# A change to a kernel

A Trainium2 kernel in raw Bass. Each change is traced through the code before it is run; then its result is given, and at the end why.

## The inputs

The reference program's inputs, by name, type and shape:

~~~text
x: float32 [6250, 128]
src: int32 [100000]
dst: int32 [100000]
edge_attr_16: float32 [100000, 16]
edge_attr_64: float32 [100000, 64]
edge_type_16: int32 [100000]
edge_weight: float32 [100000]
node_vec: float32 [6250]
L0_gnn_W_rel: float32 [3, 16, 128, 128]
L0_gnn_b_rel: float32 [3, 128]
L0_gnn_W_loop: float32 [3, 128, 128]
L0_gnn_W_gat: float32 [3, 128, 128]
L0_gnn_attn_l: float32 [3, 4, 32]
L0_gnn_attn_r: float32 [3, 4, 32]
L0_gnn_b_gat: float32 [3, 128]
L0_gnn_W_fuse: float32 [256, 128]
L0_gnn_b_fuse: float32 [128]
L0_gnn_W_gate: float32 [129, 128]
L0_gnn_b_gate: float32 [128]
L1_gnn_W1: float32 [128, 128]
L1_gnn_b1: float32 [128]
L1_gnn_g1: float32 [128]
L1_gnn_bt1: float32 [128]
L1_gnn_We1: float32 [256, 128]
L1_gnn_be1: float32 [128]
L1_gnn_We2: float32 [128, 1]
L1_gnn_be2: float32 [1]
L1_gnn_Wn1: float32 [128, 128]
L1_gnn_bn1: float32 [128]
L1_gnn_Wn2: float32 [128, 1]
L1_gnn_bn2: float32 [1]
L1_gnn_Wg: float32 [256, 128]
L1_gnn_bg: float32 [128]
L1_gnn_g2: float32 [128]
L1_gnn_bt2: float32 [128]
L2_gnn_W_lin: float32 [128, 128]
L2_gnn_W_edge: float32 [128, 16]
L2_gnn_att_src: float32 [1, 4, 32]
L2_gnn_att_dst: float32 [1, 4, 32]
L2_gnn_att_edge: float32 [1, 4, 32]
L2_gnn_bias: float32 [128]
L2_gnn_ln_gamma: float32 [128]
L2_gnn_ln_beta: float32 [128]
L3_gnn_Wt: float32 [1, 64]
L3_gnn_bt: float32 [64]
L3_gnn_Wq1: float32 [128, 128]
L3_gnn_bq1: float32 [128]
L3_gnn_Wk1: float32 [128, 128]
L3_gnn_bk1: float32 [128]
L3_gnn_Wv1: float32 [128, 128]
L3_gnn_bv1: float32 [128]
L3_gnn_We1: float32 [128, 128]
L3_gnn_Wskip1: float32 [128, 128]
L3_gnn_bskip1: float32 [128]
L3_gnn_Wq2: float32 [128, 128]
L3_gnn_bq2: float32 [128]
L3_gnn_Wk2: float32 [128, 128]
L3_gnn_bk2: float32 [128]
L3_gnn_Wv2: float32 [128, 128]
L3_gnn_bv2: float32 [128]
L3_gnn_We2: float32 [128, 128]
L3_gnn_Wskip2: float32 [128, 128]
L3_gnn_bskip2: float32 [128]
~~~

## The kernel

This version passes the check below. Parts that the changes do not touch are left out, as marked.

~~~python
from contextlib import ExitStack
import concourse.bass as bass
from concourse import mybir
F32 = mybir.dt.float32
BF16 = mybir.dt.bfloat16
I32 = mybir.dt.int32
U32 = mybir.dt.uint32
ALU = mybir.AluOpType
ACT = mybir.ActivationFunctionType
AX = mybir.AxisListType.X
P = 128
NODES, EDGES, D = 6250, 100000, 128
RELS, HEADS, DH = 16, 4, 32
# ... lines 14 to 23 left out
GPS = 4
ST = GPS * GT
NGROUPS = (EDGES + NBINS * (GE - 1)) // GE
NSUPER = -(-NGROUPS // GPS)
NGROUPS = NSUPER * GPS
NTILES = NGROUPS * GT
SLOTS = NTILES * P
SLOTS_SB = ST * P
RING = 4
REC = 64 + 16 + 4
SOURCE, PLACE, TYPE, WEIGHT = 80, 81, 82, 83
HZ = DH + 1
ZW = HEADS * HZ
BIG = 1e30
# ... lines 38 to 40 left out
    def __init__(self, engine, sem, start=0):
        self.engine, self.sem, self.start, self.n = engine, sem, start, 0
    def link(self, ins):
        ins.then_inc(self.sem, 1)
        self.n += 1
        self.engine.wait_ge(self.sem, self.start + self.n)
# ... lines 47 to 60 left out
def hold(engine, sem, value):
    if not isinstance(value, int) or value > 0:
        engine.wait_ge(sem, value)
def park(engine):
    engine.nop(nofuse=True)
# ... lines 66 to 75 left out
def over_bins(vec):
    return vec[:, :].unsqueeze(1).to_broadcast([P, NB, D])
# ... lines 78 to 94 left out
    def buffer(self, name, shape=(P, NB, D), dt=F32):
        return self.stack.enter_context(self.g.nc.sbuf_tensor(f"{self.name}_{name}", list(shape), dt))
    def gathers_before(self, slots=RING):
        before = list(self.g.seen)
# ... lines 99 to 104 left out
def flip(pe, g, src, tile_ready, ready, flipped):
    pe.wait_ge(tile_ready, ready)
    for j in range(NB):
        ins = pe.transpose(g.bank[0][:, j * D:(j + 1) * D], src[:, j, :], g.ident[:, :])
    ins.then_inc(flipped, 1)
def keep_flipped(act, g, dst, flipped, value, kept):
    act.wait_ge(flipped, value)
    act.activation(flat(dst), g.bank[0][:, 0:NB * D], ACT.Copy).then_inc(kept, 1)
# ... lines 113 to 120 left out
def normalise(v, c, tile, square, stat, variance_ready, deviation_ready, value):
    def wide(col):
        return stat[:, col, :].unsqueeze(2).to_broadcast([P, NB, D])
    c.link(v.tensor_reduce(stat[:, 0, :], tile[:, :, :], AX, ALU.add))
    c.link(v.tensor_scalar(stat[:, 0, :], stat[:, 0, :], 1.0 / D, None, ALU.mult))
    c.link(v.tensor_tensor(tile[:, :, :], tile[:, :, :], wide(0), ALU.subtract))
# ... lines 127 to 136 left out
def attended(v, c, g, t, tile, denom):
    z = g.acc[:, bins_of(t), D:D + ZW].rearrange("p b (h z) -> p b h z", h=HEADS)
    c.link(v.tensor_scalar(denom[:, :, :], z[:, :, :, DH], 1e-16, None, ALU.add))
    c.link(v.reciprocal(denom[:, :, :], denom[:, :, :]))
    c.link(v.tensor_tensor(heads_of(tile[:, :, :]), z[:, :, :, 0:DH],
                           denom[:, :, :].unsqueeze(3).to_broadcast([P, NB, HEADS, DH]), ALU.mult))
ATTENDED_LINKS = 3
def node_scores(v, c, zrow, prod, weights, out):
    z = zrow[:, :, :].rearrange("p b (h z) -> p b h z", h=HEADS)[:, :, :, 0:DH]
    w = weights[:, :].rearrange("p (h c) -> p h c", h=HEADS).unsqueeze(1).to_broadcast([P, NB, HEADS, DH])
# ... lines 147 to 152 left out
def attention_sources(g, name, inp, w_z, flip_w, w_src, w_dst, layer=None):
    a, nc = g.a, g.nc
    rel = layer is not None
    with Pass(g, name) as p:
# ... lines 157 to 167 left out
        loaded, wflip, wkept = p.semaphore("weights_in"), p.semaphore("weight_flipped"), p.semaphore("weight_kept")
# ... lines 169 to 181 left out
        with nc.Block() as block:
# ... lines 183 to 223 left out
            def _(pe):
                pe.wait_ge(loaded, n_loads)
                weight = wz_in
                if flip_w:
                    pe.transpose(g.bank[1][:, 0:D], wz_in[:, :], g.ident[:, :]).then_inc(wflip, 1)
# ... lines 229 to 253 left out
            def _(act):
                if flip_w:
                    act.wait_ge(wflip, 1)
                    act.activation(wz[:, :], g.bank[1][:, 0:D], ACT.Copy).then_inc(wkept, 1)
                def step(t):
# ... lines 259 to 263 left out
                    act.activation(zv[:, :, :, 0:DH].rearrange("p b h z -> p (b h) z"),
                                   g.bank[1][:, 0:NB * D].rearrange("p (k z) -> p k z", z=DH), ACT.Copy
                                   ).then_inc(z_kept, 1)
                    if rel:
                        for j in range(NB):
                            act.wait_ge(rel_made, t * 2 * NB + 2 * j + 1)
                            slot_free(act, even_out, t, j)
                            act.activation(typed[j % 2][:, :, 0:D], g.bank[2][:, :].rearrange("p (r c) -> p r c", c=D),
                                           ACT.Copy).then_inc(even_read, 1)
                            act.wait_ge(rows_ready, t + 1)
                            act.activation(typed[j % 2][:, :, D:D + ZW],
                                           zrow[:, j, :].unsqueeze(1).to_broadcast([P, RELS // 2, ZW]), ACT.Copy
# ... lines 276 to 278 left out
            def _(v):
# ... lines 280 to 283 left out
                def step(t):
# ... lines 285 to 289 left out
                    ins = node_scores(v, d, zrow, prod, asrc, zv[:, :, :, DH])
# ... lines 291 to 296 left out
                    d.link(v.tensor_tensor(er[:, :, :], er[:, :, :], part[0], ALU.subtract))
                    d.link(v.tensor_scalar(part[1], er[:, :, :], 1.0, None, ALU.mult))
                    v.tensor_tensor(part[2], er[:, :, :], part[1], ALU.subtract).then_inc(dst_kept, 1)
                    d.end(PER)
                    if rel:
# ... lines 302 to 304 left out
                        for j in range(NB):
# ... lines 306 to 309 left out
                            v.tensor_copy(typed[2 + j % 2][:, :, D:D + ZW],
                                          zrow[:, j, :].unsqueeze(1).to_broadcast([P, RELS // 2, ZW])
# ... lines 312 to 412 left out
def gated_sources(g):
    a, nc = g.a, g.nc
    with Pass(g, "source1") as p:
# ... lines 416 to 427 left out
        with nc.Block() as block:
            @block.sync
            def _(sp):
# ... lines 431 to 438 left out
                sp.dma_start(nv[0:LAST, NBINS - 1:NBINS], a["node_vec"][full:NODES].unsqueeze(1)
# ... lines 440 to 465 left out
            def _(act):
                def step(t):
# ... lines 468 to 474 left out
                    act.activation(row[:, :, D:2 * D], bank_tiles(g, 2), ACT.Copy).then_inc(a_kept, 1)
# ... lines 476 to 507 left out
def gated_close(g):
    a, nc = g.a, g.nc
    with Pass(g, "close1") as p:
# ... lines 511 to 519 left out
        with nc.Block() as block:
# ... lines 521 to 550 left out
            def _(v):
                v.wait_ge(loaded, 64)
                PER = 2 * NORM_LINKS + 7
                def step(t):
# ... lines 555 to 562 left out
                    d.link(v.tensor_tensor(ag[:, :, :], ag[:, :, :], hc[:, :, :], ALU.subtract))
# ... lines 564 to 573 left out
def edge_attention_close(g):
    a, nc = g.a, g.nc
    with Pass(g, "close2") as p:
# ... lines 577 to 582 left out
        with nc.Block() as block:
# ... lines 584 to 589 left out
            def _(act):
                def step(t):
                    deviation(act, stat, variance_ready, 2 * t + 1, deviation_ready)
                    act.wait_ge(low_ready, t + 1)
                    act.activation(flat(low), flat(low), ACT.Exp).then_inc(low_made, 1)
# ... lines 595 to 617 left out
def conv_sources(g, k, inp):
    a, nc = g.a, g.nc
    with Pass(g, f"source3{k}") as p:
# ... lines 621 to 628 left out
        with nc.Block() as block:
# ... lines 630 to 658 left out
            def _(v):
# ... lines 660 to 664 left out
                rz = row[:, :, D:D + ZW].rearrange("p b (h z) -> p b h z", h=HEADS)[:, :, :, 0:DH]
                bv = b["v"][:, :].rearrange("p (h c) -> p h c", h=HEADS).unsqueeze(1).to_broadcast([P, NB, HEADS, DH])
                def step(t):
# ... lines 668 to 677 left out
                    v.tensor_scalar(g.dst[:, bins_of(t), :], qs[:, :, :], float(DH) ** -0.5, None, ALU.mult)
# ... lines 679 to 724 left out
    step((0, 0), None, None)
    step((0, 1), (0, 0), None)
    for s in range(RING):
        full(0, s)
    with engine.Fori(1, (NSUPER - 2) // RING) as q:
        for s in range(RING):
            full(q, s)
    end = (NSUPER - 2) // RING
    step(None, (end, 1), (end, 0))
    step(None, None, (end, 1))
def superblock_pairs(engine, step):
    step((0, 0), None)
    for s in range(RING):
        step(after((0, s)), (0, s))
    full = (NSUPER - 1) // RING
    with engine.Fori(1, full) as q:
        for s in range(RING):
            step(after((q, s)), (q, s))
    for s in range(NSUPER - 1 - RING * full):
        step(after((full, s)), (full, s))
    step(None, (full, NSUPER - 1 - RING * full))
def number(qs):
    return qs[0] * RING + qs[1]
def after(qs):
    return (qs[0] + (qs[1] + 1) // RING, (qs[1] + 1) % RING)
def tiles_of(u):
    return bass.ds(u * ST, ST)
def load_bin(engine, g, u, k):
# ... lines 753 to 760 stand in the diff
    R, TURN = len(rows), 2 * RING
    def fetch(u, s):
        pool.tensor_copy(ring[:, s * ST:(s + 1) * ST], index[:, tiles_of(u)]).then_inc(ring_kept, 1)
    def one(q, s, more=True):
        u = q * TURN + s
        hold(pool, sums_made, GPS * (u - R + 1))
        park(pool)
        if more:
            fetch(u + 1, (s + 1) % TURN)
        pool.wait_ge(ring_kept, u + 1)
        park(pool)
        for j in range(ST):
            pool.indirect_dma_start(out=rows[s % R][:, j, :], out_offset=None, in_=table,
                                    in_offset=bass.IndirectOffsetOnAxis(ap=ring[:, s * ST + j:s * ST + j + 1], axis=0)
                                    ).then_inc(gathered[s % R], 16)
    fetch(0, 0)
    for s in range(TURN):
        one(0, s)
    with pool.Fori(1, NSUPER // TURN) as q:
        for s in range(TURN):
            one(q, s)
    left = NSUPER % TURN
    for s in range(left):
        one(NSUPER // TURN, s, more=s < left - 1)
def attention_edges(g, name, table, index, scored_edges=False, conv=None):
    a, nc = g.a, g.nc
    Z = 0 if scored_edges else D
    W = Z + ZW
    A0 = 0 if conv is None and not scored_edges else Z
    ACC0 = D - Z + A0
    with Pass(g, name) as p:
        spare = g.h[:, :, :].rearrange("p b c -> p (b c)")
        rows = [spare[:, s * ST * W:(s + 1) * ST * W].rearrange("p (t c) -> p t c", c=W) for s in range(RING - 1)]
        rows.append(p.buffer("rows3", (P, ST, W))[:, :, :])
        ring = p.buffer("ring", (P, 2 * RING * ST), U32)
        onehot = [p.buffer(f"onehot{s}", (P, ST, P)) for s in range(RING)]
        if conv is None:
            flippedT = [p.buffer(f"onehotT{s}", (P, ST, P), BF16) for s in range(2)]
            narrow = p.buffer("narrow_onehot", (P, ST, P), BF16)
            narrow_made = p.semaphore("narrow_made")
        else:
            room = g.edge_score[:, :, :].rearrange("p t h -> p (t h)")
            flippedT = [p.buffer("onehotT0", (P, ST, P))[:, :, :],
                        room[:, 2 * ST * P:3 * ST * P].rearrange("p (t c) -> p t c", c=P)]
# ... lines 805 to 821 stand in the diff
            w_e = p.buffer("w_e", (P, D))
            feat = room[:, 0:2 * ST * P].rearrange("p (s c) -> p s c", s=2)
            feat_in = [p.semaphore(f"feat_in{s}") for s in range(2)]
            w_in, half_ready, half_taken = p.semaphore("w_in"), p.semaphore("half_ready"), p.semaphore("half_taken")
# ... lines 826 to 832 stand in the diff
        def loads(n):
            return 16 * (n[0] * (RING // 2) + (n[1] // 2 + 1))
        with nc.Block() as block:
            @block.gpsimd
            def _(pool):
                gather_rows(pool, g, table, index, ring, rows, ring_kept, sums_made, gathered)
            @block.sync
            def _(sp):
                if conv is not None:
                    sp.dma_start(w_e[:, :], a[f"L3_gnn_We{conv}"]).then_inc(w_in, 16)
                def load(q, s):
                    u = q * 2 + s
                    if conv is not None:
                        hold(sp, half_ready, 2 * (u - 1))
                        park(sp)
                        sp.dma_start(feat[:, s, :], g.edge_feat[:, bass.ds(u * (ST * P), ST * P)]
                                     ).then_inc(feat_in[s], 16)
                    hold(sp, top_made, u - 1)
                    park(sp)
                    sp.dma_start(fresh[s][:, :], g.fresh_d[bass.ds(u * SLOTS_SB, SLOTS_SB + 1)].partition_broadcast(HEADS)
                                 ).then_inc(fresh_in[s], 16)
                load(0, 0)
                load(0, 1)
                with sp.Fori(1, NSUPER // 2) as q:
                    load(q, 0)
                    load(q, 1)
            @block.tensor
            def _(pe):
                if conv is not None:
                    pe.wait_ge(w_in, 16)
                def flip_onehot(n):
                    u, s = number(n), n[1]
                    hold(pe, flipped_kept, u)
                    if conv is None:
# ... lines 867 to 869 left out
                    else:
                        pe.wait_ge(onehot_made, u + 1)
                        hold(pe, half_taken, 2 * u)
                        for j in range(ST):
                            ins = pe.transpose(flip_b[:, j * P:(j + 1) * P], onehot[s][:, j, :], g.ident[:, :])
                    ins.then_inc(onehot_flipped, 1)
                def spread_dst(n, bins):
                    u, s = number(n), n[1] % 2
                    pe.wait_ge(flipped_kept, u + 1)
                    hold(pe, score_made, u)
                    for j in range(ST):
                        ins = pe.matmul(dst_b[:, j * 3 * HEADS:(j + 1) * 3 * HEADS], flippedT[s][:, j, :],
                                        dst_parts(g)[:, bass.ds(bins[j // GT], 1), 0:3 * HEADS]
                                        .rearrange("p b c -> p (b c)"), start=True, stop=True)
                    ins.then_inc(dst_spread, 1)
                def spread_half(n, half, bins):
                    u, s = number(n), n[1] % 2
                    if half == 0:
                        pe.wait_ge(flipped_kept, u + 1)
                        pe.wait_ge(feat_in[s], loads(n))
                    hold(pe, half_taken, 2 * u + half)
                    for j in range(ST // 2):
                        tile = half * (ST // 2) + j
                        pe.matmul(flip_b[:, j * P:(j + 1) * P], flippedT[s][:, tile, :],
                                  g.dst[:, bass.ds(bins[tile // GT], 1), :].rearrange("p b c -> p (b c)"),
                                  start=True, stop=True)
                        ins = pe.matmul(flip_b[:, 512 + j * P:512 + (j + 1) * P],
                                        feat[:, s, tile * P:(tile + 1) * P], w_e[:, :], start=True, stop=True)
                    ins.then_inc(half_ready, 1)
# ... lines 899 to 922 stand in the diff
                                        start=j == k * GT, stop=j == (k + 1) * GT - 1)
                    ins.then_inc(sums_made, 1)
                def step(n, m, o):
                    bins = []
                    if o:
# ... lines 928 to 948 stand in the diff
            @block.scalar
            def _(act):
                def narrow_ahead(n):
                    act.wait_ge(onehot_made, number(n) + 1)
                    hold(act, onehot_flipped, number(n))
                    act.activation(narrow[:, :, :].rearrange("p t c -> p (t c)"),
                                   onehot[n[1]][:, :, :].rearrange("p t c -> p (t c)"), ACT.Copy
                                   ).then_inc(narrow_made, 1)
                def step(n, m, o):
                    if n:
                        u, s = number(n), n[1] % 2
                        act.wait_ge(onehot_flipped, u + 1)
                        if conv is None:
                            hold(act, dst_spread, u - 1)
                        else:
                            hold(act, half_ready, 2 * (u - 1))
                        act.activation(flippedT[s][:, :, :].rearrange("p t c -> p (t c)"),
                                       narrow_b[:, :] if conv is None else flip_b[:, :], ACT.Copy).then_inc(flipped_kept, 1)
                    if m:
                        u, s = number(m), m[1]
                        act.wait_ge(top_turned, u + 1)
# ... lines 970 to 976 stand in the diff
                    narrow_ahead((0, 0))
                superblocks(act, step)
# ... lines 979 to 991 stand in the diff
                        v.wait_ge(gathered[s], seen[s] + 16 * ST * (n[0] + 1))
                    tiles = slice(half * (ST // 2), (half + 1) * (ST // 2))
                    v.wait_ge(half_ready, 2 * u + half + 1)
                    e = flip_b[:, 512:1024].rearrange("p (t c) -> p t c", c=D)
                    qd = flip_b[:, 0:512].rearrange("p (t c) -> p t c", c=D)
                    kr = rows[s][:, tiles, 0:D]
                    zr = zrows(s)[:, tiles, :, 0:DH]
# ... lines 999 to 1024 stand in the diff
                def make_score(n, c):
                    u, s = number(n), n[1]
                    sc = score[s % 2][:, :, :]
                    if conv is not None:
                        v.wait_ge(half_taken, 2 * u + 2)
                        v.tensor_reduce(sc, rows[s][:, :, 0:D].rearrange("p t (h c) -> p t h c", h=HEADS), AX, ALU.add
                                        ).then_inc(score_made, 1)
                        return
                    v.wait_ge(gathered[s], seen[s] + 16 * ST * (n[0] + 1))
                    v.wait_ge(dst_spread, u + 1)
                    c.link(v.tensor_reduce(spread[:, :, :].rearrange("p t h -> p (t h)"),
                                           dst_b.rearrange("p (b k) -> p b k", k=3), AX, ALU.add))
                    c.link(v.tensor_tensor(sc, zrows(s)[:, :, :, DH], spread[:, :, :], ALU.add))
                    if scored_edges:
                        c.link(v.tensor_tensor(sc, sc, g.edge_score[:, tiles_of(u), :], ALU.add))
                    v.scalar_tensor_tensor(sc, sc, 0.2, sc, ALU.mult, ALU.max).then_inc(score_made, 1)
                def weigh_rows(m):
# ... lines 1042 to 1048 stand in the diff
                    az = g.acc[:, bass.ds(bins[0], 1), D:D + ZW].rearrange("p b (h z) -> p (b h) z", h=HEADS)
                    v.wait_ge(rate_made, u + 1)
                    c.link(v.scalar_tensor_tensor(factor[:, :], rate[s][:, :], g.hot[:, bass.ds(u, 1)],
                                                  g.cold[:, bass.ds(u, 1)].to_broadcast([P, HEADS]), ALU.mult, ALU.add))
                    hold(v, sums_taken, GPS * u)
                    v.tensor_tensor(az, az, factor[:, :].unsqueeze(2).to_broadcast([P, HEADS, HZ]), ALU.mult
                                    ).then_inc(sums_scaled, 1)
                def add_sums(o, k, bins):
                    u = number(o)
                    v.wait_ge(sums_made, GPS * u + k + 1)
                    if k == 0:
                        v.wait_ge(sums_scaled, u + 1)
                    hold(v, sums_taken, GPS * u + k)
                    part = g.acc[:, bass.ds(bins[k], 1), ACC0:D + ZW].rearrange("p b c -> p (b c)")
                    v.tensor_tensor(part, part, sum_b[k % 2], ALU.add).then_inc(sums_taken, 1)
                def step(n, m, o):
                    if o is None:
                        start = LA if m else 0
                    else:
                        start = 2 * LA + LB + number(o) * (LA + LB + LC)
                        if m is None:
# ... lines 1070 to 1094 stand in the diff
                    assert c.n == (LA if n else 0) + (LB if m else 0) + (LC if o else 0)
                onehot_ahead((0, 0))
                superblocks(v, step)
def plain_sums(g):
    return g.acc[:, :, :].rearrange("p b c -> p (b c)")[:, 0:NBINS * D].rearrange("p (b c) -> p b c", c=D)
def gated_edges(g):
    a, nc = g.a, g.nc
    W = 2 * D + 1
    with Pass(g, "edges1") as p:
        ring = p.buffer("ring", (P, 2 * RING * ST), U32)
        sums = plain_sums(g)
        spare = g.acc[:, :, :].rearrange("p b c -> p (b c)")[:, NBINS * D:]
        rows = [spare[:, s * ST * W:(s + 1) * ST * W].rearrange("p (t c) -> p t c", c=W) for s in range(RING - 1)]
        rows.append(p.buffer("rows3", (P, ST, W))[:, :, :])
        onehot = [p.buffer(f"onehot{s}", (P, ST, P)) for s in range(RING)]
        flippedT = p.buffer("onehotT", (P, ST, P))
        we2, be2 = p.buffer("we2", (P, D)), p.buffer("be2", (P, 1))
        dot, gate = p.buffer("dot", (P, ST)), p.buffer("gate", (P, ST))
        wt, bt = p.buffer("wt", (P, 64)), p.buffer("bt", (P, 64))
        feat = [p.buffer(f"feat{s}", (P, ST, P)) for s in range(2)]
        rel, half_pi = p.buffer("rel", (P, ST)), p.buffer("half_pi", (P, 1))
        room = g.edge_score[:, :, :].rearrange("p t h -> p (t h)")
        featT = room[:, 0:2 * ST * P].rearrange("p (s c) -> p s c", s=2)
        turns, angle = (room[:, at:at + ST * 64].rearrange("p (t k) -> p t k", t=ST)
                        for at in (2 * ST * P, 2 * ST * P + ST * 64))
        gathered, seen = g.gathered, p.gathers_before()
        message_in = [p.semaphore(f"message_in{s}") for s in range(2)]
        feat_out = [p.semaphore(f"feat_out{s}") for s in range(2)]
        (ring_kept, onehot_made, onehot_flipped, flipped_kept, dst_spread, dot_made, gate_made, rows_weighted,
         sums_made, sums_taken, chain, loaded, angle_made, cos_made, feat_flipped, featT_kept) = (
             p.semaphore(n) for n in (
                 "ring_kept", "onehot_made", "onehot_flipped", "flipped_kept", "dst_spread", "dot_made", "gate_made",
                 "rows_weighted", "sums_made", "sums_taken", "chain", "weights_in", "angle_made", "cos_made",
# ... lines 1128 to 1130 left out
        with nc.Block() as block:
            @block.gpsimd
            def _(pool):
                gather_rows(pool, g, g.table1, g.src_idx, ring, rows, ring_kept,
                            sums_made, gathered)
# ... lines 1136 to 1164 left out
            def _(pe):
                def step(n, o):
                    if n:
                        u, s = number(n), n[1] % 2
                        bins = [load_bin(pe, g, u, 0)]
                        pe.wait_ge(onehot_made, u + 1)
                        hold(pe, flipped_kept, u)
                        for j in range(ST):
                            ins = pe.transpose(flip_b[:, j * P:(j + 1) * P], onehot[n[1]][:, j, :], g.ident[:, :])
                        ins.then_inc(onehot_flipped, 1)
                        bins.append(load_bin(pe, g, u, 1))
                    if o:
                        sum_group(o, 0)
                    if n:
                        bins.append(load_bin(pe, g, u, 2))
                    if o:
                        sum_group(o, 1)
                    if n:
                        bins.append(load_bin(pe, g, u, 3))
                    if n:
                        pe.wait_ge(flipped_kept, u + 1)
                        hold(pe, dot_made, u)
                        for j in range(ST):
                            ins = pe.matmul(dst_b[:, j * P:(j + 1) * P], flippedT[:, j, :],
                                            g.dst[:, bass.ds(bins[j // GT], 1), :].rearrange("p b c -> p (b c)"),
# ... lines 1190 to 1193 left out
                    if n:
# ... lines 1195 to 1197 left out
                        for j in range(ST):
                            ins = pe.transpose(feat_b[:, j * P:(j + 1) * P], feat[s][:, j, :], g.ident[:, :])
# ... lines 1200 to 1202 left out
                def sum_group(o, k):
                    u, s = number(o), o[1]
                    if k == 0:
                        pe.wait_ge(rows_weighted, u + 1)
                    hold(pe, sums_taken, GPS * u + k - 1)
                    for j in range(k * GT, (k + 1) * GT):
                        ins = pe.matmul(sum_b[k % 2], onehot[s][:, j, :], rows[s][:, j, 0:D],
                                        start=j == k * GT, stop=j == (k + 1) * GT - 1)
                    ins.then_inc(sums_made, 1)
                superblock_pairs(pe, step)
            @block.scalar
            def _(act):
                act.wait_ge(loaded, 64)
                act.wait_ge(chain, 1)
                def step(n, o):
                    if not n:
                        return
                    u, s = number(n), n[1] % 2
                    act.wait_ge(onehot_flipped, u + 1)
                    hold(act, dst_spread, u)
                    act.activation(flippedT[:, :, :].rearrange("p t c -> p (t c)"), flip_b[:, :], ACT.Copy
# ... lines 1224 to 1230 left out
                    act.activation(featT[:, s, :], feat_b[:, :], ACT.Copy).then_inc(featT_kept, 1)
                    act.wait_ge(dot_made, u + 1)
                    hold(act, rows_weighted, u)
# ... lines 1234 to 1236 left out
            def _(v):
# ... lines 1238 to 1242 left out
                def ahead(n):
                    hold(v, sums_made, GPS * (number(n) - RING + 1))
                    make_onehot(v, g, number(n), onehot[n[1]], onehot_made)
                def take(o, k, bins):
                    u = number(o)
                    v.wait_ge(sums_made, GPS * u + k + 1)
                    acc = sums[:, bass.ds(bins[k], 1), :].rearrange("p b c -> p (b c)")
                    v.tensor_tensor(acc, acc, sum_b[k % 2], ALU.add).then_inc(sums_taken, 1)
                    v.wait_ge(sums_taken, GPS * u + k + 1)
                def step(n, o):
                    if o:
                        u, s = number(o), o[1]
                        v.wait_ge(gate_made, u + 1)
                        rh = rows[s][:, :, 0:D]
                        v.tensor_tensor(rh, rh, gate[:, :].unsqueeze(2).to_broadcast([P, ST, D]), ALU.mult
                                        ).then_inc(rows_weighted, 1)
                        bins = load_bins(v, g, u)
                    if n:
                        u, s = number(n), n[1]
# ... lines 1262 to 1264 left out
                        c.link(v.tensor_tensor(rel[:, :], rows[s][:, :, 2 * D], g.rel_t[:, tiles_of(u)],
                                               ALU.subtract))
                        c.link(v.tensor_tensor(angle[:, :, :], rel[:, :].unsqueeze(2).to_broadcast(wide),
                                               wt[:, :].unsqueeze(1).to_broadcast(wide), ALU.mult))
                        c.link(v.tensor_tensor(angle[:, :, :], angle[:, :, :],
                                               bt[:, :].unsqueeze(1).to_broadcast(wide), ALU.add))
                    if o:
                        take(o, 0, bins)
                    if n:
                        c.link(v.tensor_scalar(turns[:, :, :], angle[:, :, :], 1.0 / TWO_PI, 12582912.0, ALU.mult,
                                               ALU.add))
                        c.link(v.tensor_scalar(turns[:, :, :], turns[:, :, :], 12582912.0, None, ALU.subtract))
                        c.link(v.scalar_tensor_tensor(angle[:, :, :], turns[:, :, :], -C1, angle[:, :, :], ALU.mult,
                                                      ALU.add))
                    if o:
                        take(o, 1, bins)
# ... lines 1281 to 1288 left out
                    if o:
                        take(o, 2, bins)
                    if n:
                        c.link(v.scalar_tensor_tensor(ra, ra, 0.0, we2[:, :].unsqueeze(1).to_broadcast([P, ST, D]),
# ... lines 1293 to 1295 left out
                    if o:
                        take(o, 3, bins)
                    if n:
                        ahead(after(n))
# ... lines 1300 to 1304 left out
def program(nc, a, out):
    ctx = ExitStack()
    with ctx:
# ... lines 1308 to 1315 left out
        bank = [ctx.enter_context(nc.psum_tensor(f"bank{i}", [P, 1024], F32)) for i in range(4)]
# ... lines 1317 to 1328 left out
        ident = sb("ident", [P, P])
        identb = sb("identb", [P, P], BF16)
        ones = sb("ones", [P, P])
        before = sb("before", [P, P])
        place1 = sb("place1", [P, P])
# ... lines 1334 to 1348 left out
        with ExitStack() as ph:
# ... lines 1350 to 1353 left out
            with nc.Block() as block:
# ... lines 1355 to 1367 left out
                def _(v):
# ... lines 1369 to 1371 left out
                    v.memset(ones[:, :], 1.0)
# ... lines 1373 to 1375 left out
                    v.tensor_scalar(place1[:, :], place0[:, :], 1.0, None, ALU.add)
                    v.tensor_scalar(ident[:, :], place0[:, :], row[:, 0:1], None, ALU.is_equal)
# ... lines 1378 to 1380 left out
                    for j in range(HEADS):
                        v.memset(headmask[DH * j:DH * (j + 1), j:j + 1], 1.0)
        with ExitStack() as ph:
# ... lines 1384 to 1398 left out
            gnum = tb("gnum", [110, GPS])
            gcmp = tb("gcmp", [110, GPS, NBINS])
            gbin, gbin_i = tb("gbin", [110, GPS]), tb("gbin_i", [110, GPS], I32)
            gnum_i = tb("gnum_i", [110, GPS], I32)
# ... lines 1403 to 1422 left out
            def make_hot(v, k, s, T):
                at = bass.ds(k * CH, T)
                v.tensor_tensor(place_hot[s][:, 0:T, :], place0[:, :].unsqueeze(1).to_broadcast([P, T, P]),
                                place[:, at].unsqueeze(2).to_broadcast([P, T, P]), ALU.is_equal)
                return v.tensor_tensor(bin_hot[s][:, 0:T, :],
                                       place0[:, 0:NBINS].unsqueeze(1).to_broadcast([P, T, NBINS]),
                                       ebin[:, at].unsqueeze(2).to_broadcast([P, T, NBINS]), ALU.is_equal)
            with nc.Block() as block:
                @block.sync
                def _(sp):
                    for t, name in ((dst_i, "dst"), (src_i, "src"), (type_i, "edge_type_16"), (weight, "edge_weight")):
                        sp.wait_ge(ends_made, 1)
                        sp.dma_start(t[:, 0:FULL], a[name][0:HEAD].rearrange("(p t) -> p t", p=P)).then_inc(lists_in, 16)
                        sp.dma_start(t[0:EDGES - HEAD, FULL:TILES], a[name][HEAD:EDGES].unsqueeze(1)).then_inc(lists_in, 16)
# ... lines 1437 to 1451 left out
                    sp.dma_start(bins_d[0:1].bitcast(I32).unsqueeze(0), gbin_i[0:1, 0:1]).then_inc(bins_out, 16)
                    sp.wait_ge(bins_out, 32)
                    sp.dma_start(bin_row[:, :], bins_d[1:NGROUPS + 1].bitcast(I32).unsqueeze(0)).then_inc(bins_in, 16)
# ... lines 1455 to 1458 left out
                def _(pool):
                    pool.iota(gnum_i[:, :], [[1, GPS]], base=0, channel_multiplier=GPS).then_inc(gnum_made, 1)
                @block.scalar
                def _(act):
                    act.wait_ge(dst_flipped, 1)
                    act.activation(flippedT[:, 0:6, :].rearrange("p c q -> p (c q)"), bank[1][:, 0:6 * P], ACT.Copy
                                   ).then_inc(dst_kept, 1)
                    act.activation(flippedT[0:TILES - 6 * P, 6, :], bank[1][0:TILES - 6 * P, 6 * P:7 * P], ACT.Copy
                                   ).then_inc(dst_kept, 1)
                @block.vector
                def _(v):
# ... lines 1470 to 1500 left out
                    c.link(v.tensor_tensor_scan(last[:, :], ones[:, 0:NBINS], ngr[:, :], 0.0, ALU.mult, ALU.add))
                    c.link(v.tensor_tensor(ngr[:, :], last[:, :], ngr[:, :], ALU.subtract))
# ... lines 1503 to 1505 left out
                    c.link(v.tensor_tensor(gcmp[:, :, :], last[0:110, :].unsqueeze(1).to_broadcast([110, GPS, NBINS]),
                                           gnum[:, :].unsqueeze(2).to_broadcast([110, GPS, NBINS]), ALU.is_le))
# ... lines 1508 to 1511 left out
                def _(pe):
                    pe.wait_ge(dst_made, 1)
                    for b in range(7):
                        w = min(P, TILES - b * P)
                        ins = pe.transpose(bank[1][0:w, b * P:(b + 1) * P], dst_f[:, b * P:b * P + w], ident[:, :])
# ... lines 1517 to 1527 left out
                    pe.matmul(bank[2][:, 0:NBINS], ones[:, :], counts[:, :], start=True, stop=True)
                    pe.matmul(bank[2][:, 512:512 + NBINS], before[:, :], counts[:, :], start=True, stop=True)
                    pe.matmul(bank[3][:, 512:513], ones[:, :], wsum[:, :], start=True, stop=True).then_inc(summed, 1)
# ... lines 1531 to 1563 left out
            with nc.Block() as block:
# ... lines 1565 to 1581 left out
                def _(pe):
                    def rank_chunk(k, q, s, T, _):
# ... lines 1584 to 1590 left out
                        for t in range(T):
                            if t < T - 1:
                                pe.matmul(bank[1][:, t * NBINS:(T - 1) * NBINS], place_hot[s][:, t, :],
                                          bin_hot[s][:, t, :].unsqueeze(1).to_broadcast([P, T - 1 - t, NBINS]),
# ... lines 1595 to 1607 left out
                def _(act):
                    def pack(k, q, s, T, _):
                        act.wait_ge(place_flipped, k + 1)
                        hold(act, found_made, k - 1)
                        act.activation(placeT[s][:, 0:T, :].rearrange("p t c -> p (t c)"),
                                       bank[0][:, :].bitcast(BF16)[:, 0:T * P], ACT.Copy).then_inc(place_kept, 1)
# ... lines 1614 to 1617 left out
                        act.activation(r[0:n, 0:T, 0:64], a64[s].rearrange("p (t c) -> p t c", c=64)[0:n, 0:T, :], ACT.Copy
                                       ).then_inc(attrs_packed, 1)
                        act.activation(r[0:n, 0:T, 64:80], a16[s].rearrange("p (t c) -> p t c", c=16)[0:n, 0:T, :], ACT.Copy
# ... lines 1621 to 1623 left out
                def _(v):
# ... lines 1625 to 1628 left out
                    def rank_chunk(k, q, s, T, T_next):
# ... lines 1630 to 1641 left out
                        if T > 1:
                            v.tensor_tensor(taken_before[:, 1:T, :],
                                            bank[1][:, 0:(T - 1) * NBINS].rearrange("p (t c) -> p t c", c=NBINS),
                                            now.unsqueeze(1).to_broadcast([P, T - 1, NBINS]), ALU.add)
# ... lines 1646 to 1678 left out
        with ExitStack() as ph:
# ... lines 1680 to 1693 left out
            with nc.Block() as block:
# ... lines 1695 to 1712 left out
                def _(pe):
                    pe.wait_ge(fold_made, 1)
                    pe.matmul(bank[0][:, 0:HEADS * 16], ones[:, :], wmask[:, :, :].rearrange("p h k -> p (h k)"),
                              start=True, stop=True).then_inc(folded, 1)
                @block.vector
                def _(v):
                    v.wait_ge(weights_in, 32)
                    c = Chain(v, chain)
                    c.link(v.tensor_tensor(wmask[:, :, :], w_edge[:, :].unsqueeze(1).to_broadcast([P, HEADS, 16]),
                                           headmask[:, :].unsqueeze(2).to_broadcast([P, HEADS, 16]), ALU.mult))
# ... lines 1723 to 1726 left out
                    def take(q, s):
# ... lines 1728 to 1737 left out
                        d.link(v.tensor_tensor(prod[:, :, :, :], r[:, :, 64:80].unsqueeze(2).to_broadcast([P, CT, HEADS, 16]),
                                               wfold[:, :, :].unsqueeze(1).to_broadcast([P, CT, HEADS, 16]), ALU.mult))
# ... lines 1740 to 1746 left out
        with ExitStack() as ph:
# ... lines 1748 to 1750 left out
            key, key_before = tb("key", [NSUPER, SLOTS_SB]), tb("key_before", [NSUPER, SLOTS_SB])
            bins, bins_before = tb("bins", [NSUPER, GPS], I32), tb("bins_before", [NSUPER, GPS], I32)
            new, new_bin = tb("new", [NSUPER, SLOTS_SB]), tb("new_bin", [NSUPER, GPS])
            starts = tb("starts", [NSUPER, SLOTS_SB], BF16)
# ... lines 1755 to 1760 left out
            with nc.Block() as block:
                @block.sync
                def _(sp):
                    sp.wait_ge(ends_made, 2)
                    sp.dma_start(key_d[0:1].unsqueeze(0), ends[:, :]).then_inc(key_out, 16)
                    sp.dma_start(fresh_d[SLOTS:SLOTS + 1].unsqueeze(0), endb[:, :]).then_inc(starts_out, 16)
                    sp.dma_start(bins[:, :], bins_d[1:NGROUPS + 1].bitcast(I32).rearrange("(p g) -> p g", p=NSUPER)
# ... lines 1768 to 1781 left out
                    sp.dma_start(first_d.unsqueeze(1), first[:, :]).then_inc(starts_out, 16)
# ... lines 1783 to 1786 left out
                def _(pe):
                    for b in range(7):
                        w = min(P, NTILES - b * P)
                        ins = pe.transpose(bank[1][0:w, b * P:(b + 1) * P], places[:, b * P:b * P + w], ident[:, :])
                    ins.then_inc(key_flipped, 1)
                @block.scalar
                def _(act):
                    act.wait_ge(key_flipped, 1)
                    act.activation(keyT[:, 0:6, :].rearrange("p c q -> p (c q)"), bank[1][:, 0:6 * P], ACT.Copy
                                   ).then_inc(key_kept, 1)
                    act.activation(keyT[0:LASTW, 6, :], bank[1][0:LASTW, 6 * P:7 * P], ACT.Copy).then_inc(key_kept, 1)
                @block.vector
                def _(v):
                    v.memset(ends[:, :], -5.0).then_inc(ends_made, 1)
                    v.memset(endb[:, :], -BIG).then_inc(ends_made, 1)
# ... lines 1802 to 1804 left out
                    c.link(v.tensor_tensor(new_bin[:, :], bins[:, :], bins_before[:, :], ALU.not_equal))
                    at = new[:, :].rearrange("p (k q) -> p k q", k=GPS)[:, :, 0]
                    c.link(v.tensor_tensor(at, at, new_bin[:, :], ALU.max))
                    v.tensor_scalar(starts[:, :], new[:, :], -BIG, None, ALU.mult).then_inc(starts_made, 1)
# ... lines 1809 to 1814 left out
        g.nc, g.a, g.out, g.sem, g.bank, g.rec, g.edge_feat = nc, a, out, sem, bank, rec, edge_feat
        g.table0, g.table1, g.table2, g.table3 = table0, table1, table2, table3
        g.ident, g.identb, g.place1, g.ones = ident, identb, place1, ones
# ... lines 1818 to 1837 left out
        attention_edges(g, "edges31", table3, src_idx, conv=1)
        conv_close(g, last=False)
        conv_sources(g, 2, h)
        attention_edges(g, "edges32", table3, src_idx, conv=2)
# ... lines 1842 to 1864 left out
~~~

## The check

Each version is built for the chip and then run in the instruction-level simulator with its race detector on. The run must end, and the outputs must be finite and agree with the reference within bounds. A version can fail by a data race, a semaphore race, a deadlock, NaN or inf, wrong values, a read of memory that it has not written, or a refusal by the build. The simulator fills memory that was never written with NaN and refuses most reads of bytes that still belong to an earlier tile. The race detector takes semaphore waits and drains, with what follows from them, as order. Queue order serves between TensorE's matmuls and transposes, except in the row-tile case below; on another engine it does not order a compute instruction's write after an earlier compute instruction's read, whatever the distance. It also counts as data races, when nothing orders them, two engines on one PSUM bank and 32-partition quadrant, reads included; two matmuls from different row tiles of one tiling mode into one bank and quadrant; and two Pool instructions in which different Q7 cores both read or both write the same 16 partitions, the cores being counted from each operand's start partition. A wait on an engine's compute instruction covers its earlier compute instructions. Most reads of SBUF or PSUM bytes last written under another tensor's name are refused, padding included.

## Change 1, to the kernel above

~~~diff
--- before.py
+++ after.py
@@ -753,8 +753,9 @@
     return engine.value_load(g.bin_row[0:1, bass.ds(u * GPS + k, 1)], min_val=0, max_val=NBINS - 1)
 def load_bins(engine, g, u):
     return [load_bin(engine, g, u, k) for k in range(GPS)]
-def make_onehot(v, g, u, onehot, onehot_made):
-    v.tensor_tensor(onehot[:, :, :], g.place1[:, :].unsqueeze(1).to_broadcast([P, ST, P]),
+def make_onehot(v, g, u, onehot, onehot_made, place1=None):
+    place1 = g.place1[:, :] if place1 is None else place1
+    v.tensor_tensor(onehot[:, :, :], place1.unsqueeze(1).to_broadcast([P, ST, P]),
                     g.places[:, tiles_of(u)].unsqueeze(2).to_broadcast([P, ST, P]), ALU.is_equal
                     ).then_inc(onehot_made, 1)
 def gather_rows(pool, g, table, index, ring, rows, ring_kept, sums_made, gathered):
@@ -805,17 +806,16 @@
         score = [p.buffer(f"score{s}", (P, ST, HEADS)) for s in range(2)]
         arg, spread = p.buffer("arg", (P, ST, HEADS)), p.buffer("spread", (P, ST, HEADS))
         fresh = [p.buffer(f"fresh{s}", (HEADS, SLOTS_SB + 1), BF16) for s in range(2)]
-        rising = p.buffer("rising", (HEADS, SLOTS_SB))
         top = [p.buffer(f"top{s}", (HEADS, SLOTS_SB)) for s in range(2)]
-        fall, falls = p.buffer("fall", (HEADS, 1)), p.buffer("falls", (HEADS, HEADS))
+        fall = p.buffer("fall", (HEADS, 1))
         rate = [p.buffer(f"rate{s}", (P, HEADS)) for s in range(2)]
         factor = p.buffer("factor", (P, HEADS))
         gathered, seen = g.gathered, p.gathers_before()
         (ring_kept, onehot_made, onehot_flipped, flipped_kept, dst_spread, score_made, score_turned, rising_made, top_made,
-         falls_made, top_turned, arg_made, weight_made, rate_made, sums_scaled, rows_weighted, sums_made, sums_taken,
+         fall_made, top_turned, arg_made, weight_made, weight_kept, rate_made, sums_scaled, rows_weighted, sums_made, sums_taken,
          chain, cleared) = (p.semaphore(n) for n in (
              "ring_kept", "onehot_made", "onehot_flipped", "flipped_kept", "dst_spread", "score_made", "score_turned",
-             "rising_made", "top_made", "falls_made", "top_turned", "arg_made", "weight_made", "rate_made", "sums_scaled",
+             "rising_made", "top_made", "fall_made", "top_turned", "arg_made", "weight_made", "weight_kept", "rate_made", "sums_scaled",
              "rows_weighted", "sums_made", "sums_taken", "chain", "cleared"))
         fresh_in = [p.semaphore(f"fresh_in{s}") for s in range(2)]
         if conv is not None:
@@ -826,7 +826,9 @@
         flip_b = g.bank[0]
         narrow_b, dst_b = flip_b[:, 0:512].bitcast(BF16), flip_b[:, 512:512 + 3 * ST * HEADS]
         score_b = g.bank[1]
-        top_b, fall_b = g.bank[2][:, 0:ST * HEADS], g.bank[2][:, 512:512 + HEADS]
+        top_b, fall_b = g.bank[2][:, 0:ST * HEADS], g.bank[2][:, ST * HEADS:(ST + 1) * HEADS]
+        place_b, weight_b = g.bank[2][:, P:2 * P], g.bank[2][:, 512:512 + ST * HEADS]
+        weight_t = weight_b.rearrange("p (t h) -> p t h", h=HEADS)
         sum_b = [g.bank[3][:, 512:512 + W - A0], g.bank[3][:, 0:W - A0]]
         def zrows(s):
             return rows[s][:, :, Z:Z + ZW].rearrange("p b (h z) -> p b h z", h=HEADS)
@@ -899,24 +901,26 @@
                 def turn_scores(n):
                     u, s = number(n), n[1] % 2
                     pe.wait_ge(score_made, u + 1)
-                    hold(pe, rising_made, u)
+                    hold(pe, top_made, u)
                     for j in range(ST):
                         ins = pe.transpose(score_b[0:HEADS, j * P:(j + 1) * P], score[s][:, j, :], g.ident[:, :])
                     ins.then_inc(score_turned, 1)
                 def turn_top(m):
                     u, s = number(m), m[1] % 2
-                    pe.wait_ge(falls_made, u + 1)
+                    pe.wait_ge(fall_made, u + 1)
                     hold(pe, arg_made, u)
                     hold(pe, rate_made, u)
                     park(pe)
                     for j in range(ST):
                         pe.transpose(top_b[:, j * HEADS:(j + 1) * HEADS], top[s][:, j * P:(j + 1) * P],
                                      g.ident[0:HEADS, 0:HEADS])
-                    pe.matmul(fall_b, g.ones[0:HEADS, :], falls[:, :], start=True, stop=True).then_inc(top_turned, 1)
+                    pe.matmul(fall_b, fall[:, 0:1].to_broadcast([HEADS, P]), g.ident[0:HEADS, 0:HEADS],
+                              start=True, stop=True).then_inc(top_turned, 1)
                 def sum_group(o, k):
                     u, s = number(o), o[1]
                     if k == 0:
                         pe.wait_ge(rows_weighted, u + 1)
+                        pe.wait_ge(weight_kept, u + 1)
                     hold(pe, sums_taken, GPS * u + k - 1)
                     for j in range(k * GT, (k + 1) * GT):
                         ins = pe.matmul(sum_b[k % 2], onehot[s][:, j, :], rows[s][:, j, A0:W],
@@ -928,21 +932,25 @@
                         sum_group(o, 0)
                     if n:
                         flip_onehot(n)
-                        bins += [load_bin(pe, g, number(n), k) for k in range(GPS)]
+                        bins += [load_bin(pe, g, number(n), k) for k in range(2)]
                     if o:
                         sum_group(o, 1)
-                    if m:
-                        turn_top(m)
+                    if n:
+                        bins += [load_bin(pe, g, number(n), k) for k in range(2, GPS)]
                     if n and conv is None:
                         spread_dst(n, bins)
                     if n and conv is not None:
                         spread_half(n, 0, bins)
                     if o:
                         sum_group(o, 2)
+                    if m and conv is not None:
+                        turn_top(m)
                     if n and conv is not None:
                         spread_half(n, 1, bins)
                     if o:
                         sum_group(o, 3)
+                    if m and conv is None:
+                        turn_top(m)
                     if n:
                         turn_scores(n)
                 superblocks(pe, step)
@@ -970,7 +978,9 @@
                         hold(act, sums_scaled, u - 1)
                         act.activation(rate[s % 2][:, :], fall_b, ACT.Exp).then_inc(rate_made, 1)
                         act.wait_ge(arg_made, u + 1)
-                        act.activation(zrows(s)[:, :, :, DH], arg[:, :, :], ACT.Exp).then_inc(weight_made, 1)
+                        hold(act, rows_weighted, u)
+                        act.activation(weight_b, arg[:, :, :].rearrange("p t h -> p (t h)"), ACT.Exp).then_inc(weight_made, 1)
+                        act.activation(zrows(s)[:, :, :, DH], arg[:, :, :], ACT.Exp).then_inc(weight_kept, 1)
                     if n and conv is None:
                         narrow_ahead(after(n))
                 if conv is None:
@@ -979,13 +989,14 @@
             @block.vector
             def _(v):
                 v.memset(top[1][:, :], 0.0).then_inc(cleared, 1)
-                v.wait_ge(cleared, 1)
+                v.tensor_copy(place_b, g.place1[:, :]).then_inc(cleared, 1)
+                v.wait_ge(cleared, 2)
                 LA = 3 if scored_edges else 2
-                LB = 1
+                LB = 0
                 LC = 1
                 def onehot_ahead(n):
                     hold(v, sums_made, GPS * (number(n) - RING + 1))
-                    make_onehot(v, g, number(n), onehot[n[1]], onehot_made)
+                    make_onehot(v, g, number(n), onehot[n[1]], onehot_made, place_b)
                 def convolve_half(n, half, c):
                     u, s = number(n), n[1]
                     if half == 0:
@@ -999,26 +1010,28 @@
                     v.tensor_tensor(zr, zr, e.rearrange("p t (h c) -> p t h c", h=HEADS), ALU.add)
                     c.link(v.tensor_tensor(kr, kr, e, ALU.add))
                     v.tensor_tensor(kr, kr, qd, ALU.mult).then_inc(half_taken, 1)
-                def find_top(m, c):
+                def scan_up(m):
                     u, s = number(m), m[1] % 2
                     v.wait_ge(score_turned, u + 1)
                     v.wait_ge(fresh_in[s], loads(m))
-                    v.tensor_tensor_scan(rising[:, :], fresh[s][:, 0:SLOTS_SB], score_b[0:HEADS, :],
+                    v.tensor_tensor_scan(score_b[0:HEADS, :], fresh[s][:, 0:SLOTS_SB], score_b[0:HEADS, :],
                                          top[1 - s][:, SLOTS_SB - 1:SLOTS_SB], ALU.add, ALU.max).then_inc(rising_made, 1)
+                def scan_down(m):
+                    u, s = number(m), m[1] % 2
                     hold(v, top_turned, u - 1)
                     v.wait_ge(rising_made, u + 1)
-                    v.tensor_tensor_scan(top[s][:, ::-1], fresh[s][:, SLOTS_SB:0:-1], rising[:, ::-1], -BIG,
+                    v.tensor_tensor_scan(top[s][:, ::-1], fresh[s][:, SLOTS_SB:0:-1], score_b[0:HEADS, ::-1], -BIG,
                                          ALU.add, ALU.max).then_inc(top_made, 1)
+                def find_fall(m):
+                    u, s = number(m), m[1] % 2
                     v.wait_ge(top_made, u + 1)
-                    c.link(v.tensor_scalar(fall[:, :], top[1 - s][:, SLOTS_SB - 1:SLOTS_SB], top[s][:, 0:1], 0.0,
-                                           ALU.subtract, ALU.min))
                     hold(v, top_turned, u)
-                    v.tensor_scalar(falls[:, :], g.ident[0:HEADS, 0:HEADS], fall[:, 0:1], None, ALU.mult
-                                    ).then_inc(falls_made, 1)
+                    v.tensor_scalar(fall[:, :], top[1 - s][:, SLOTS_SB - 1:SLOTS_SB], top[s][:, 0:1], 0.0,
+                                    ALU.subtract, ALU.min).then_inc(fall_made, 1)
                 def subtract_top(m):
                     u, s = number(m), m[1]
-                    v.wait_ge(top_turned, u + 1)
-                    hold(v, weight_made, u)
+                    v.wait_ge(rate_made, u + 1)
+                    hold(v, weight_kept, u)
                     v.tensor_tensor(arg[:, :, :].rearrange("p t h -> p (t h)"),
                                     score[s % 2][:, :, :].rearrange("p t h -> p (t h)"), top_b, ALU.subtract
                                     ).then_inc(arg_made, 1)
@@ -1042,7 +1055,7 @@
                     u, s = number(m), m[1]
                     v.wait_ge(weight_made, u + 1)
                     zr = zrows(s)[:, :, :, 0:DH]
-                    v.tensor_tensor(zr, zr, zrows(s)[:, :, :, DH:HZ].to_broadcast([P, ST, HEADS, DH]), ALU.mult
+                    v.tensor_tensor(zr, zr, weight_t.unsqueeze(3).to_broadcast([P, ST, HEADS, DH]), ALU.mult
                                     ).then_inc(rows_weighted, 1)
                 def scale_sums(o, c, bins):
                     u, s = number(o), o[1] % 2
@@ -1070,25 +1083,33 @@
                             start -= LA
                     c = Chain(v, chain, start)
                     if m:
-                        find_top(m, c)
+                        scan_up(m)
                     if o:
                         bins = load_bins(v, g, number(o))
                         scale_sums(o, c, bins)
                         add_sums(o, 0, bins)
+                    if m:
+                        scan_down(m)
+                    if o:
                         add_sums(o, 1, bins)
+                    if m:
+                        find_fall(m)
                     if n and conv is not None:
                         convolve_half(n, 0, c)
-                    if m:
-                        subtract_top(m)
                     if o:
                         add_sums(o, 2, bins)
                     if n and conv is not None:
+                        if m:
+                            subtract_top(m)
+                        onehot_ahead(after(n))
                         convolve_half(n, 1, c)
                     if n:
                         make_score(n, c)
                     if o:
                         add_sums(o, 3, bins)
-                    if n:
+                    if m and (conv is None or n is None):
+                        subtract_top(m)
+                    if n and conv is None:
                         onehot_ahead(after(n))
                     if m:
                         weigh_rows(m)
~~~

### Trace

**Step 1. Hunks in order.**
- `make_onehot` takes an optional `place1`.
- Buffers `rising` and `falls` go and `fall` stays. Semaphore `falls_made` becomes `fall_made`, and `weight_kept` is new.
- PSUM views: `fall_b` moves beside `top_b`. `place_b` and `weight_b` are new in `g.bank[2]`.
- PE: `turn_scores` holds on `top_made`, `turn_top` on `fall_made`. The fall matmul has new operands, `sum_group` also waits `weight_kept`, and bin loads and `turn_top` move.
- ACT: the weights are written twice, to `weight_b` and to the rows.
- DVE init: a copy into `place_b`, with `cleared` awaited at 2. `LB` becomes 0.
- DVE: `find_top` is split in three. The first scan writes `score_b` in place, `subtract_top` waits `rate_made`, `weigh_rows` reads `weight_t`, and the step order changes.

**Step 2. Geometry.** `flip_b` has 1024 columns and takes `ST * P`, so ST=8 and GT=2. Each `g.bank[i]` is 4 KiB per partition, two hardware banks. In `g.bank[2]`, `top_b` is columns 0:32, `fall_b` 32:36 and `place_b` 128:256, all in the first half (2A). `weight_b` is 512:544 (2B). No bytes overlap. All three engines now touch 2A, so each pair needs order.

**Step 3. Is PE ordered against DVE's `place_b` reads?** Take n=5, m=4, o=3 with `conv` None. DVE read `place_b` in step n=4 (`onehot_ahead`). `turn_top(4)` waits `fall_made` >= 5, incremented by `find_fall(4)` later in DVE's queue, and a wait covers earlier instructions. The next `place_b` read follows `subtract_top(4)`, which waits `rate_made` >= 5. ACT increments that only after `top_turned` >= 5. For conv, `onehot_ahead(after(n))` also comes after `subtract_top(m)`. At n=0 with m None nothing else is in 2A, since `turn_top(0)` needs `fall_made` 1. PE and DVE never meet there.

**Step 4. ACT on 2A.** ACT reads `fall_b` after `top_turned` u+1, hence after `fall_made` u+1 and every earlier DVE read. DVE's next 2A reads, of `top_b` and `place_b`, sit behind `rate_made` u+1. Had `subtract_top` kept its wait on `top_turned`, ACT and DVE would both read 2A; the line `v.wait_ge(rate_made, u + 1)` prevents that. `hold(pe, arg_made, u)` and `hold(pe, rate_made, u)` protect the older readers.

**Step 5. Bank 2B.** ACT writes `weight_b` behind `hold(act, rows_weighted, u)`, so `weigh_rows(u-1)` has finished reading. DVE reads behind `weight_made` u+1. The second exp writes only column DH of the rows, while `weigh_rows` writes columns 0:DH. Those are different bytes. `arg` is rewritten only after `hold(v, weight_kept, u)`, which covers both exps. `sum_group` waits both `rows_weighted` and `weight_kept` at k=0, so the full row is ready.

**Step 6. Does the fall matmul destroy `place_b`?** `start=True` clears the written bits over 2A, not data, as the Trainium skill's PSUM page says. Nothing accumulates in 2A, so the DVE-written copy stays. Matmul and transposes both have K=4 from partition 0, the same row tile, so queue order suffices. The stationary operand is `fall` repeated over 128 columns, the moving one is ident 4x4: out[p,h] = sum over k of fall[k]*ident[k,h] = fall[h]. That matches the old ones times diagonal. Shapes [4,128] and [4,4] give [128,4].

**Step 7. In-place scan.** `scan_up` reads bf16 `fresh` from SBUF and fp32 `score_b` from PSUM, one PSUM tensor input, and writes fp32 at the same addresses. Each element is read before its own result is stored. `scan_down` waits `rising_made` u+1 and reads it reversed. The output spans two hardware banks; the Trainium skill does not say a DVE write may not. `turn_scores(n)` overwrites after `hold(pe, top_made, u)`, that is after `scan_down(n-1)`. For u=0 the hold is absent and no reader exists.

**Step 8. DVE write after read on `top`, `fall` and `score`.** `scan_down(5)` writes `top[1]`; `find_fall(4)` read its last column. `subtract_top(4)` waited `rate_made` 5, which follows `top_turned` 5 and `fall_made` 5, so the read is over. PE's read of `top[1]` for u=3 is covered by `hold(v, top_turned, u - 1)` = 4. `fall` is rewritten after `hold(v, top_turned, u)`. `make_score(5)` writes `score[1]`, last read by `subtract_top(3)`; `weigh_rows(3)` waited `weight_made` 4, beyond `arg_made` 4. `fresh` is reloaded behind `top_made`, as the last scan needs.

**Step 9. Does the chain count still agree?** `find_fall` has no link, so LB=0. For n=1, start=LA. For o=0, start=2*LA, after two steps with n. The last step gives 2*LA+(N-1)*(LA+LC)-LA = N*LA+(N-1)*LC, the true total. With conv, each half links once, LA=2. The closing assert holds in every case.

**Step 10. Circular waits, conv None, n=5.** PE: sums(3,0), flip(5), sums(3,1), spread(5), sums(3,2), sums(3,3), `turn_top(4)`, `turn_scores(5)`. DVE: `scan_up(4)`, adds 0 and 1 with `scan_down` and `find_fall`, add 2, score(5), add 3, `subtract_top(4)`, onehot(6), weigh(4). Sums(3,3) needs `sums_taken` 14, met by add 1. Score(5) needs the spread, earlier on PE. `subtract_top(4)` needs `turn_top(4)`, whose `fall_made` came earlier. ACT then takes rate, exps and narrow(6), which needs onehot(6), issued before weigh. Sums(4,0) in the next step needs weigh(4) and `weight_kept` 5. No cycle.

**Step 11. Circular waits, conv.** PE: sums 0, flip, sums 1, half 0, sums 2, `turn_top(4)`, half 1, sums 3, `turn_scores(5)`. `turn_top(4)` needs `find_fall(4)`, placed before `convolve_half(n, 0)`. DVE subtracts before asking for half 1, and PE's half 1 needs only the first half taken. `onehot_ahead(6)` asks `sums_made` 4*3=12, finished a step before. In the tail step with n None, the subtraction runs under `n is None`, after add 3. PE's sums 3 follows `turn_top`, whose `fall_made` came earlier. This also runs through.

**Step 12. Start.** The copy into `place_b` and the memset each raise `cleared` once, and DVE waits 2 before the first `onehot_ahead`. Every new view has a writer under the same `g.bank[2]` tensor. `Pass` and its semaphore allocation are left out, so order against the previous pass is not visible beyond the `Block` boundary. In `make_onehot` only `place_b` is in PSUM, and in `weigh_rows` only `weight_t`. PE's bins still load in order 0 to 3.

**Step 13. Weighing.** No printed line opens a race, a cycle or a wrong value. The riskiest new access is DVE's `place_b` read in a bank that PE writes and ACT reads. It is closed by `v.wait_ge(rate_made, u + 1)` ahead of it and `pe.wait_ge(fall_made, u + 1)` behind it. What remains open is the two-bank PSUM write of the scan. The forecast is a pass.

Verdict before the run: it passes the check (chance of passing: 82 in 100).

### Result

The version passed the check. It also gave the right result on a Trainium2 chip.

## Why change 1 passed

A near version failed with a data race:

~~~text
PsumBankConflict: PSUM bank conflict (core 0): Activation READ(bank2) and the earlier DVE READ(bank2) both use PSUM bank 4, partitions 0-31, and nothing orders them: the earlier instruction is DVE instruction #2219 and engine Activation is only synchronized with DVE instructions through #2215.
Prior Instruction I-4626 : DVE TensorTensor wait:S[edges00_top_turned]>=1 out=[dt.float32@edges00_arg_set:[[32, 128], [1, 32]]] in=[dt.float32@edges00_score0_set:[[32, 128], [1, 32]], dt.float32@bank2_set:[[1024, 128], [1, 32]]] op=AluOpType.subtract  update:S[edges00_arg_made]++1
[cut]
~~~

From that version to this one:

~~~diff
--- before.py
+++ after.py
@@ -828,5 +828,5 @@
         score_b = g.bank[1]
         top_b, fall_b = g.bank[2][:, 0:ST * HEADS], g.bank[2][:, ST * HEADS:(ST + 1) * HEADS]
-        place_b, weight_b = g.bank[2][:, 512:512 + P], g.bank[2][:, 512 + P:512 + P + ST * HEADS]
+        place_b, weight_b = g.bank[2][:, P:2 * P], g.bank[2][:, 512:512 + ST * HEADS]
         weight_t = weight_b.rearrange("p (t h) -> p t h", h=HEADS)
         sum_b = [g.bank[3][:, 512:512 + W - A0], g.bank[3][:, 0:W - A0]]
@@ -981,6 +981,5 @@
                         hold(act, rows_weighted, u)
                         act.activation(weight_b, arg[:, :, :].rearrange("p t h -> p (t h)"), ACT.Exp).then_inc(weight_made, 1)
-                        act.wait_ge(weight_made, u + 1)
-                        act.activation(zrows(s)[:, :, :, DH], weight_t, ACT.Copy).then_inc(weight_kept, 1)
+                        act.activation(zrows(s)[:, :, :, DH], arg[:, :, :], ACT.Exp).then_inc(weight_kept, 1)
                     if n and conv is None:
                         narrow_ahead(after(n))
@@ -1032,6 +1031,6 @@
                 def subtract_top(m):
                     u, s = number(m), m[1]
-                    v.wait_ge(top_turned, u + 1)
-                    hold(v, weight_made, u)
+                    v.wait_ge(rate_made, u + 1)
+                    hold(v, weight_kept, u)
                     v.tensor_tensor(arg[:, :, :].rearrange("p t h -> p (t h)"),
                                     score[s % 2][:, :, :].rearrange("p t h -> p (t h)"), top_b, ALU.subtract
@@ -1101,7 +1100,7 @@
                         add_sums(o, 2, bins)
                     if n and conv is not None:
-                        onehot_ahead(after(n))
                         if m:
                             subtract_top(m)
+                        onehot_ahead(after(n))
                         convolve_half(n, 1, c)
                     if n:
~~~

The change moves `fall_b` from column 512 of `g.bank[2]` to `[:, ST * HEADS:(ST + 1) * HEADS]`, beside `top_b`, so both lie in one 2 KiB PSUM bank. In the passing kernel the two sat in different halves, and `subtract_top` could safely wait only for `top_turned`. Now ACT's read of `fall_b` and DVE's read of `top_b` must be ordered. The check counts two engines on one bank and quadrant, reads included. The PSUM page reports the same collision on trn2.

The line that orders them is `v.wait_ge(rate_made, u + 1)`: ACT raises `rate_made` on the activation that reads `fall_b`. Before that, PE's writes come behind `pe.wait_ge(fall_made, u + 1)`, which covers DVE's older reads.

The near version had `v.wait_ge(top_turned, u + 1)`. Its message names I-4626, the subtraction waiting on `edges00_top_turned` >= 1, against an Activation read of `bank2`, both in PSUM bank 4. The Activation instruction is not printed, but in that version's `attention_edges` `fall_b` is the only view in the first half of `g.bank[2]` that ACT reads, so it is the `fall_b` exponential.

`place_b` now shares that bank too, so in the conv passes `onehot_ahead`, which comes after `find_fall`, now follows `subtract_top` and its `rate_made` wait. In the near version `place_b` and `weight_b` shared the other half, where DVE's one-hot read could likely meet ACT's write; no printed message shows that pair (not run).

The trace in hindsight. The forecast was right. Step 4 decided it: it placed ACT's `fall_b` read and DVE's `top_b` read in one bank and named the `rate_made` wait, predicting the clash that the near version showed. Step 3 closed the same bank for `place_b` in both orders of the step. Recounted: `sums_taken` 14 for sums(3,3), `sums_made` 12 for `onehot_ahead(6)`, and N*LA+(N-1)*LC at the start of the last step all hold. The result settles step 7's open point: the DVE scan written over both banks of `score_b`, in place, passed in the simulator, and the chip run gave the right result. Step 12 left the order against the previous pass to left-out lines; the pass bears it out.

To carry over. When PSUM views are repacked into one 2 KiB bank, list every engine that reads or writes any view there, and check that the waits cover the other engine's last access to the bank, not merely the producer of the data.
